# A change to a kernel

A Trainium2 kernel in raw Bass. Each change is traced through the code before it is run; then its result is given, and at the end why.

## The inputs

From the reference program:

~~~python
kernel_name = 'mk_conv_preact_d4_conv_nchw256_r4_29c0bb'
~~~

The reference program's inputs, by name, type and shape:

~~~text
x: float32 [16, 64, 16, 16]
L0_conv_od1_ca: float32 [16, 64]
L0_conv_od1_fs: float32 [64, 16]
L0_conv_od1_fc: float32 [64, 16]
L0_conv_od1_ff: float32 [64, 16]
L0_conv_od1_fw: float32 [64, 16]
L0_conv_od1_sp: float32 [1, 64, 3, 3]
L0_conv_od1_W: float32 [64, 64]
L0_conv_bn1_g: float32 [64]
L0_conv_bn1_b: float32 [64]
L0_conv_bn1_m: float32 [64]
L0_conv_bn1_v: float32 [64]
L0_conv_od2_ca: float32 [16, 64]
L0_conv_od2_fs: float32 [64, 16]
L0_conv_od2_fc: float32 [64, 16]
L0_conv_od2_ff: float32 [128, 16]
L0_conv_od2_fw: float32 [128, 16]
L0_conv_od2_sp: float32 [1, 64, 3, 3]
L0_conv_od2_W: float32 [128, 64]
L0_conv_bn2_g: float32 [128]
L0_conv_bn2_b: float32 [128]
L0_conv_bn2_m: float32 [128]
L0_conv_bn2_v: float32 [128]
L0_conv_proj_w: float32 [64, 128]
L0_conv_bn3_g: float32 [64]
L0_conv_bn3_b: float32 [64]
L0_conv_bn3_m: float32 [64]
L0_conv_bn3_v: float32 [64]
L0_conv_ca_w1: float32 [4, 64]
L0_conv_ca_w2: float32 [64, 4]
L0_conv_sa_w: float32 [1, 2, 7, 7]
L1_conv_Wk: float32 [64, 64]
L1_conv_bk: float32 [64]
L1_conv_Wq: float32 [64, 64]
L1_conv_bq: float32 [64]
L1_conv_Wv: float32 [64, 64]
L1_conv_bv: float32 [64]
L1_conv_Wr: float32 [64, 64]
L1_conv_br: float32 [64]
L1_conv_w_dw: float32 [64, 2]
L2_conv_W3: float32 [64, 64, 3, 3]
L2_conv_W1: float32 [64, 64]
L2_conv_b: float32 [64, 8]
L3_conv_w_qk: float32 [128, 64]
L3_conv_qk_g: float32 [128]
L3_conv_qk_b: float32 [128]
L3_conv_qk_m: float32 [128]
L3_conv_qk_v: float32 [128]
L3_conv_w_v: float32 [64, 64]
L3_conv_v_g: float32 [64]
L3_conv_v_b: float32 [64]
L3_conv_v_m: float32 [64]
L3_conv_v_v: float32 [64]
L3_conv_w_pe: float32 [64, 1, 5, 5]
L3_conv_pe_g: float32 [64]
L3_conv_pe_b: float32 [64]
L3_conv_pe_m: float32 [64]
L3_conv_pe_v: float32 [64]
L3_conv_w_proj: float32 [64, 64]
L3_conv_pr_g: float32 [64]
L3_conv_pr_b: float32 [64]
L3_conv_pr_m: float32 [64]
L3_conv_pr_v: float32 [64]
~~~

## The kernel

This version passes the check below. Parts that the changes do not touch are left out, as marked.

~~~python
from contextlib import ExitStack
import numpy as np
import concourse.bass as bass
from concourse import mybir
P = 128
C = 64
NB = 16
NP = NB // 2
W = 16
HW = W * W
CH = NP // 2
NG = NP // 2
GB = 2 * NG
NK = HW // P
HEADS = 8
HD = C // HEADS
AREA = 4
AP_ = HW // AREA
NT = NP * AREA
# ... lines 20 to 34 left out
BN1, BN2, BN3, BNQ, BNK, BNV, BNPE, BNPR = range(8)
PE_HALF = 8
NBN = 10
PARAM = [("g", NBN), ("b", NBN), ("m", NBN), ("v", NBN), ("bk", 1), ("br", 1), ("w0", 1), ("hb", 8), ("pe", 25), ("pe4", 10)]
def places(table):
    at, out = 0, {}
# ... lines 41 to 46 left out
HG = 4
# ... lines 48 to 52 left out
CHAIN = ([("norm", 0)] + [(n, 0) for n in ("ctx", "gate", "taps", "conv", "spread")] + [("y1",)]
         + [(n, 1) for n in ("ctx", "gate", "taps", "conv", "spread")]
         + [("y2", 0), ("y3", 0), ("y2", 1), ("y3", 1), ("mlp1",), ("mlp2",), ("h4T", 0), ("h4T", 1), ("conv7",),
            ("add", 0), ("add", 1)]
         + [("norm", 1), ("in1", 0), ("in1", 1), ("pyramid",), ("levels", 0), ("levels", 1), ("levels_T", 0),
            ("levels_T", 1), ("scores1", 0), ("scores1", 1), ("mix", 0), ("mix", 1), ("out1", 0), ("out1", 1)]
         + [("norm", 2), ("het", 0), ("het", 1)])
LAG = 3
def pos_step(j):
    return 3 if j < 2 else 2
SCHEDULE = []
for n in range(len(CHAIN) + LAG):
    if n < len(CHAIN):
        SCHEDULE.append((*CHAIN[n], 0))
    if n == CHAIN.index(("ctx", 1)):
        SCHEDULE.append(("later_weights",))
# ... lines 69 to 79 left out
class ByGroup:
    def __init__(self, groups, axis):
        self.groups, self.axis = groups, axis
    def __getitem__(self, at):
        t = at[self.axis]
        g = (t.start if isinstance(t, slice) else t) // NG
        local = slice(t.start - NG * g, t.stop - NG * g) if isinstance(t, slice) else t - NG * g
        return self.groups[g][at[:self.axis] + (local,) + at[self.axis + 1:]]
def program(nc, x_in, const_in, weight_in, param_in, out):
# ... lines 89 to 97 left out
    with ExitStack() as ctx:
# ... lines 99 to 102 left out
        psum = ctx.enter_context(nc.psum_tensor("psum", [P, 8 * 512], F32))
        def bank(n, a=0, b=512):
            return psum[:, n * 512 + a:n * 512 + b]
        X = sb("X", NP * HW).rearrange("p (t n) -> p t n", t=NP)
# ... lines 107 to 112 left out
        def wt(name):
            return weight[:, weight_at[name][0]:weight_at[name][1]]
# ... lines 115 to 121 left out
        v_pad = sb("v_pad", NP * 400).rearrange("p (t y x) -> p t y x", t=NP, y=20)
# ... lines 123 to 129 left out
        bn_s, bn_t, bn_ve = sm(NBN), sm(NBN), sm(NBN)
# ... lines 131 to 196 left out
        xn3 = take(NP * HW).rearrange("p (t n) -> p t n", t=NP)
        q3, k3 = (take(2 * 512).rearrange("p (s t m) -> p s t m", s=2, t=8) for _ in range(2))
        km = take(2 * 4 * 512).rearrange("p (s t h m) -> p s t h m", s=2, t=8, h=HG)
        va = take(NT * 144).rearrange("p (t b h e) -> p t b h e", t=NT, b=2, h=HEADS, e=9)
# ... lines 201 to 212 left out
        x_loaded = [sem(f"x_loaded{j}") for j in range(CH)]
# ... lines 214 to 218 left out
        names = ("half_ready pad_ready bn_ve_ready bn_pow_ready bias_ready bn_ready row_ready zero_ready zero3_ready diag_ready pe4_ready "
                 "xmean_ready y1_mm h1_ready y2_mm h2_ready y3_mm h3_ready max_ready mean_ready mlp1_mm mlp1_ready "
                 "mlp2_mm cag_tanh cag_ready h4_ready h4T_mm sT_part sT_ready conv7_mm map3_ready map3_mm  "
                 "k_mm  kbias_ready ek_ready ekT_mm ekT_ready xT_mm xT_ready vT_mm vT_ready qT_mm ql_ready "
# ... lines 223 to 229 stand in the diff
        (half_ready, pad_ready, bn_ve_ready, bn_pow_ready, bias_ready, bn_ready, row_ready, zero_ready, zero3_ready, diag_ready, pe4_ready,
         xmean_ready, y1_mm, h1_ready, y2_mm, h2_ready, y3_mm, h3_ready, max_ready, mean_ready, mlp1_mm, mlp1_ready,
         mlp2_mm, cag_tanh, cag_ready, h4_ready, h4T_mm, sT_part, sT_ready, conv7_mm, map3_ready, map3_mm,
         k_mm, kbias_ready, ek_ready, ekT_mm, ekT_ready, xT_mm, xT_ready, vT_mm, vT_ready, qT_mm, ql_ready,
# ... lines 234 to 240 stand in the diff
            [sem(f"{n}{i + 1}") for i in range(2)] for n in (
                "ctx_mm", "ctx_ready", "gate_mm", "gate_tanh", "gate_ready", "dyn_ready", "taps_mm", "taps_ready", "map_mm", "map_ready",
# ... lines 243 to 246 left out
        gn_mv, gn_avg, gn_var, gn_pow, gn_coef, xn_ready = (
            [sem(f"{n}_{g}") for g in range(2)] for n in ("gn_mv", "gn_avg", "gn_var", "gn_pow", "gn_coef", "xn_ready"))
        xn_flat = xn_pad.rearrange("p t y x -> p (t y x)")
        def rows_from(g, q):
            same, cross = (64 * (q // 2) + 32 * s for s in (q % 2, 1 - q % 2))
            return [(c, (NG * g) * ROWS_X + dy * (W + 2)) for c, dy in ((same, 0), (same, 1), (same, 2), (cross, 1))]
# ... lines 253 to 255 left out
        where = {}
        def claim(pe, key, sem_of_reader, value, kind="bulk"):
            n = ring[kind][claimed[kind] % len(ring[kind])]
            claimed[kind] += 1
            if n in reader:
                pe.wait_ge(*reader[n])
            reader[n] = (sem_of_reader, value)
            where[key] = n
            return n
        block = ctx.enter_context(nc.Block())
        @block.tensor
        def _(pe):
            mm, tr = nc.tensor.matmul, nc.tensor.transpose
# ... lines 269 to 294 left out
            def tap_sums(i, g):
                src = conv_in[i][0]
                pe.wait_ge(pad_ready, PADS * (i + 1))
                pe.wait_ge(dyn_ready[i], 3 * g + 1)
                pe.wait_ge(*((xn_ready[g], NG), (h1_ready, NG * (g + 1)))[i])
                n = claim(pe, ("taps", i, g), taps_ready[i], g + 1)
                for dy in range(3):
                    for tt in range(NG):
                        last = mm(bank(n, 0, HW)[32 * tt:32 * tt + 32, :], wsps[i][:, NG * g + tt, dy, :],
                                  src[:, NG * g + tt, dy * W:dy * W + HW], start=(dy == 0), stop=(dy == 2),
                                  tile_position=(0, 32 * tt))
# ... lines 306 to 334 left out
            def y2(jj, g):
                j = 2 * g + jj
                pe.wait_ge(xs_ready[1], j + 1)
                for t in (2 * j, 2 * j + 1):
                    for b in range(2):
                        n = claim(pe, ("y2", t, b), h2_ready, 2 * t + b + 1)
                        half = slice(64 * b, 64 * b + 64)
                        mm(bank(n, 0, HW), wd2[half, t, :], hs1[half, t, :], start=True, stop=True).then_inc(y2_mm, 1)
# ... lines 343 to 384 left out
            def in1(jj, g):
                j = 2 * g + jj
                ts = (2 * j, 2 * j + 1)
                pe.wait_ge(xn_ready[g], 1 * NG + 2 * jj + 2)
# ... lines 389 to 397 left out
                for key, w, mm_sem, ready in (("qT", "Wq", qT_mm, ql_ready), ("vT", "Wv", vT_mm, vT_ready)):
# ... lines 399 to 404 left out
                    last.then_inc(mm_sem, 1)
# ... lines 406 to 444 left out
            def products(t):
# ... lines 446 to 451 left out
                for s, (left, right) in enumerate(operands):
                    for k in range(NK):
                        for b in range(2):
                            half = slice(C * b, C * b + C)
# ... lines 456 to 458 left out
            def context_out(t):
# ... lines 460 to 462 left out
                for b in range(2):
                    half = slice(C * b, C * b + C)
                    last = mm(bank(n, 0, C)[half, :], ctxT[half, t, :], wr_s[half, half], start=True, stop=True,
                              tile_position=(C * b, C * b))
# ... lines 467 to 475 left out
            def out_product(t):
# ... lines 477 to 479 left out
                for b in range(2):
                    half = slice(C * b, C * b + C)
                    last = mm(bank(n, 0, HW)[half, :], mix2[half, t, 0:C], q1[half, t, :], start=True, stop=True,
                              tile_position=(C * b, C * b))
# ... lines 484 to 504 left out
            def het(jj, g, kind="bulk"):
                j = 2 * g + jj
                n = claim(pe, ("het", j), x_ready[2], 2 * j + 2, kind)
                mm(bank(n), cst("to_by_out"), X[:, 2 * j:2 * j + 2, :].rearrange("p t n -> p (t n)"), start=True, stop=False)
                pe.wait_ge(rows_ready[g], 16 * 16)
                rows = het_in[g].rearrange("p q (t y x) -> p q t y x", t=NG, y=W + 2)
                for dx in range(3):
                    for q in range(4):
                        last = mm(bank(n)[32 * q:32 * q + 32, :], hetW[:, q % 2, dx, :],
                                  rows[:, q, 2 * jj:2 * jj + 2, 0:W, dx:dx + W], start=False, stop=(dx == 2),
                                  tile_position=(0, 32 * q))
# ... lines 516 to 533 stand in the diff
                    last = tr(bank(n, a * 128, (a + 1) * 128), v_twice[:, (4 * t + a) % 8, :, :].rearrange("p r m -> p (r m)"),
                              ident)
                last.then_inc(va_mm, 1)
            def block3_pos(j, dx):
                if dx == 0:
                    pe.wait_ge(v4_ready[j % 2], 16 * 16 * (j // 2 + 1))
                    claim(pe, ("pe", j), acc_start, 2 * j + 2, "pos")
                n = where[("pe", j)]
                for c in range(4):
                    last = mm(bank(n)[32 * c:32 * c + 32, :], w4[:, c % 2, dx, :],
                              v4[:, j % 2, c, :, :, dx:dx + W], start=(dx == 0), stop=(dx == 4),
                              tile_position=(0, 32 * c))
                if dx == 4:
                    last.then_inc(pe_mm, 1)
            def scores3(t):
                j = t // 2
                if t % 2 == 0:
                    pe.wait_ge(q3_ready, j + 1)
                    pe.wait_ge(km_ready, HG * (j + 1))
                banks = [claim(pe, ("s", 4 * t + r), ssub_ready, 4 * t + r + 1, "S") for r in range(4)]
                for a2 in range(2):
                    for c in range(2):
                        a = 4 * (t % 2) + 2 * a2 + c
                        for r in range(4):
                            rows = slice(32 * r, 32 * r + 32)
                            last = mm(bank(banks[r], a2 * 256, a2 * 256 + 256)[64 * c:64 * c + 64, :],
                                      q3[rows, j % 2, a, :], km[rows, j % 2, a, :, :].rearrange("p h m -> p (h m)"),
                                      start=True, stop=True, tile_position=(32 * r, 64 * c))
                            if a2 == 1 and c == 1:
                                last.then_inc(s_mm, 1)
            def probs_T(w):
                pe.wait_ge(e3_ready, w + 1)
                n = claim(pe, ("e3T", w), e3T_ready, w + 1, "S" if w in (NT - 3, NT - 1) else "T")
# ... lines 567 to 569 left out
            def values3(w):
# ... lines 571 to 573 left out
                if r == 0:
                    pe.wait_ge(va_ready, 2 * t + 2)
                    claim(pe, ("o", t), ob_ready, t + 1, "o")
                dst = bank(where[("o", t)])[:, 0:AREA * 72].rearrange("p (a b h e) -> p a b h e", a=2, b=2, h=HEADS)
                for a2 in range(2):
                    for hp in range(2):
                        h = 4 * hh + 2 * hp
# ... lines 581 to 589 stand in the diff
                pe.wait_ge(ob_ready, t + 1)
                n = claim(pe, ("oT", t), opp_ready, t + 1, "M")
                for a2 in range(2):
                    last = tr(bank(n, a2 * 128, a2 * 128 + 128), ob[:, t % 2, a2, :], ident)
                last.then_inc(oT_mm, 1)
            def out3(t):
                pe.wait_ge(opp_ready, t + 1)
# ... lines 597 to 604 stand in the diff
                     "levels": levels1, "levels_T": levels_T, "scores1": scores1, "mix": mix1, "out1": out1, "het": het,
                     "start3": start3}
            for name, *at in SCHEDULE:
# ... lines 608 to 611 left out
            for w in range(NT + STEPS_MORE):
                t, r = divmod(w, 4)
                j, r8 = divmod(w, 8)
# ... lines 615 to 618 left out
                if 4 <= w < NT + 4:
                    values3(w - 4)
                if r == 1 and 0 <= t - 3 < NP:
# ... lines 622 to 629 stand in the diff
                    block3_v(2 * (j + 1), "M")
                if w == 1 or (1 <= j < CH and r8 == pos_step(j) - 1):
                    block3_v(2 * j + 1, "pos")
                if j < CH and 0 <= r8 - pos_step(j) < 5:
                    block3_pos(j, r8 - pos_step(j))
                if w == 1:
                    group_means(3, 1, "o")
        @block.vector
        def _(dve):
# ... lines 639 to 675 left out
            def gn_apply(l, t, dst):
                dve.wait_ge(gn_coef[t // NG], l + 1)
                src = X[:, t, :]
                if len(dst.shape) == 3:
                    src = src.rearrange("p (y x) -> p y x", y=W)
                v.tensor_scalar(dst, src, gn_rs[l][:, t:t + 1], gn_nb[l][:, t:t + 1], ALU.mult, ALU.add)\
                    .then_inc(xn_ready[t // NG], 1)
# ... lines 683 to 720 left out
            def gates(i, g):
                if i == 0 and g == 0:
# ... lines 723 to 725 left out
                    v.tensor_tensor(bn_t, par("b"), bn_t, ALU.subtract).then_inc(bn_ready, 1)
# ... lines 727 to 745 left out
            def map_input(i, g):
                xsrc, xdst = ((xn0, xs0), (h1, hs1))[i]
                for j in (2 * g, 2 * g + 1):
                    c = slice(2 * j, 2 * j + 2)
                    dve.wait_ge(map_ready[i], 2 * j + 2)
                    dve.wait_ge(*((xn_ready[g], 2 * (j % 2) + 2), (h1_ready, 2 * j + 2))[i])
                    v.scalar_tensor_tensor(out=xdst[:, c, :], in0=sp_map[i][:, c, :], scalar=1.0,
                                           in1=xsrc[:, c, W:W + HW], op0=ALU.add, op1=ALU.mult).then_inc(xs_ready[i], 1)
            def later_weights():
# ... lines 755 to 757 left out
                for at, of in ((km_s, bn_s), (km_t, bn_t)):
                    v.tensor_scalar(at, cst("headmask"), of[:, BNK:BNK + 1], None, ALU.mult).then_inc(kms_ready, 1)
                v.tensor_reduce(hb_sum, par("hb"), X_AXIS, ALU.add).then_inc(bias_ready, 1)
                v.tensor_tensor(wr_s, wt("Wr"), wt("w0_row"), ALU.mult).then_inc(row_ready, 1)
# ... lines 762 to 775 left out
            def channel_gate(g):
                dve.wait_ge(cag_tanh, g + 1)
                own = cag[:, NG * g:NG * (g + 1)]
                v.tensor_scalar(own, own, 0.5, 0.5, ALU.mult, ALU.add).then_inc(cag_ready, 1)
# ... lines 780 to 785 left out
            def map_sums(jj, g):
                j = 2 * g + jj
                dve.wait_ge(h4T_mm, j + 1)
                src = bank(where[("h4T", j)]).rearrange("p (q k b c) -> p q k b c", q=2, k=NK, b=2)
# ... lines 790 to 797 left out
            def mean4(g):
                dve.wait_ge(sT_part, 4 * (g + 1))
                own_images = sT[:, 0, :, GB * g:GB * (g + 1)]
                v.tensor_scalar(own_images, own_images, 1.0 / C, None, ALU.mult).then_inc(sT_ready, 1)
# ... lines 802 to 822 left out
            def level_max(j, s):
                c = slice(2 * j, 2 * j + 2)
                if s == 0:
                    src = xn1[:, c, :]
                    dve.wait_ge(xn_ready[j // 2], 1 * NG + 2 * (j % 2) + 2)
                else:
                    stepn = j * 2 + s - 1
                    dve.wait_ge(l_mm, stepn + 1)
                    src = bank(where[("l", stepn)]).rearrange("p (t n) -> p t n", t=2)
                step(v.tensor_reduce(lmax[s][:, c], src, X_AXIS, ALU.max))
                v.tensor_scalar(lbias[s][:, c], lmax[s][:, c], -1.0, None, ALU.mult).then_inc(lbias_ready[j // 2], 1)
            def tokens(j):
                c = slice(2 * j, 2 * j + 2)
                for key, mm_sem, dst, row, ready in (("qT", qT_mm, qT, "bq_row", ql_ready), ("vT", vT_mm, vT, "bv_row", vT_ready)):
                    dve.wait_ge(mm_sem, j + 1)
                    v.tensor_tensor(dst[:, c, :, :].rearrange("p t k c -> p (t k) c"),
                                    bank(where[(key, j)]).rearrange("p (t c) -> p t c", t=4),
                                    wt(row).unsqueeze(1).broadcast_to([P, 4, 128]), ALU.add).then_inc(ready, 1)
# ... lines 841 to 855 left out
            def scores_in(t):
# ... lines 857 to 860 left out
                v.tensor_copy(ctxT[:, t, :], bank(n, 3 * C, 4 * C)).then_inc(ctxT_ready, 1)
# ... lines 862 to 865 left out
            def mixing(j):
                c = slice(2 * j, 2 * j + 2)
                ts = (2 * j, 2 * j + 1)
# ... lines 869 to 918 left out
            def het(jj, g):
                j = 2 * g + jj
                for t in (2 * j, 2 * j + 1):
                    gn_stats(3, t, x_ready[2], t + 1)
                if jj:
# ... lines 924 to 930 stand in the diff
            def values_in(t):
                dve.wait_ge(va_mm, t + 1)
                if t == 0:
                    dve.wait_ge(zero3_ready, 7)
                src = bank(where[("va", t)]).rearrange("p (a g h d) -> p a g h d", a=AREA, g=8, h=2)
                for hh in range(2):
                    half = slice(64 * hh, 64 * hh + 64)
                    dst = va[half, 4 * t:4 * t + 4, :, :, :].rearrange("p t b (g h) e -> p t (b g) h e", h=2)
                    v.tensor_copy(dst[:, :, :, hh, 0:8], src[half, :, :, hh, :]).then_inc(va_ready, 1)
            def tap(t, i):
                dy, dx = DVE_TAPS[i]
                win = v_pad[:, t, dy:dy + W, dx:dx + W]
                a = acc[:, t % 4, :].rearrange("p (y x) -> p y x", y=W)
                if i == 0:
                    dve.wait_ge(pe_mm, t // 2 + 1)
                    q = t % 2
                    prev = bank(where[("pe", t // 2)], q * HW, (q + 1) * HW).rearrange("p (y x) -> p y x", y=W)
                    done_sem = acc_start
                else:
                    if i == 1:
                        dve.wait_ge(acc_start, t + 1)
                    else:
                        dve.wait_ge(acc_step, (ND - 1) * 2 * (t // 2) + 2 * (i - 2) + t % 2 + 1)
                    prev, done_sem = a, acc_step
                v.scalar_tensor_tensor(out=a, in0=win, scalar=pe_w[:, 5 * PE_ROWS + i:5 * PE_ROWS + i + 1], in1=prev,
                                       op0=ALU.mult, op1=ALU.add).then_inc(done_sem, 1)
            def softmax_max(w):
                dve.wait_ge(s_mm, w + 1)
                src = bank(where[("s", w)]).rearrange("p (h m) -> p h m", h=HEADS)
                v.tensor_reduce(smax[:, w, :], src, X_AXIS, ALU.max).then_inc(smax_ready, 1)
            def softmax_in(w):
                src = bank(where[("s", w)]).rearrange("p (h m) -> p h m", h=HEADS)
# ... lines 963 to 968 left out
            def normalise(t):
# ... lines 970 to 972 left out
                src = bank(where[("o", t)], 0, AREA * 72).rearrange("p (g h e) -> p g h e", g=4, h=HEADS)
                v.reciprocal(orec[:, t, :, :], src[:, :, :, 8]).then_inc(orec_ready, 1)
# ... lines 975 to 978 left out
            def add_pos(t):
                dve.wait_ge(oT_mm, t + 1)
                dve.wait_ge(acc_step, (ND - 1) * 2 * (t // 2 + 1) - 1 + t % 2)
# ... lines 982 to 985 left out
            def add_out3(t):
# ... lines 987 to 990 left out
                v.scalar_tensor_tensor(out=yout[:, t % 4, :], in0=bank(where[("y3out", t)], 0, HW),
                                       scalar=bn_s[:, BNPR:BNPR + 1], in1=X[:, t, :], op0=ALU.mult, op1=ALU.add)\
# ... lines 993 to 1001 left out
            for w in range(NT + STEPS_MORE):
                t, r = divmod(w, 4)
                j, r8 = divmod(w, 8)
                if r == 0 and 0 <= t - 2 < NP:
                    normalise(t - 2)
                if r == 0 and 0 <= t - 4 < NP:
                    add_out3(t - 4)
                if r == 2 and 0 <= t - 3 < NP:
                    add_pos(t - 3)
                if 1 <= j < CH and r8 == pos_step(j):
                    values_in(2 * j + 1)
                if w < NT:
                    softmax_max(w)
                for jj in range(CH):
                    i = w - 8 * jj - 6 - pos_step(jj)
# ... lines 1017 to 1023 left out
                if r8 == 7 and j + 1 < CH:
# ... lines 1025 to 1028 left out
        def _(act):
            a = nc.scalar
            def gates(i, g):
                act.wait_ge(gate_mm[i], g + 1)
                n_gates = (4, 6)[i]
                a.activation((gate1, gate2)[i][:, :, NG * g:NG * (g + 1)],
                             bank(where[("gate", i, g)], 0, n_gates * NG).rearrange("p (k t) -> p k t", k=n_gates),
                             ACT.Tanh, scale=0.5).then_inc(gate_tanh[i], 1)
# ... lines 1037 to 1040 left out
            def input_gate(i, g):
                for t in range(NG * g, NG * (g + 1)):
                    act.wait_ge(map_mm[i], t + 1)
                    a.activation(sp_map[i][:, t, :], bank(where[("map", i, t)], 0, HW), ACT.Tanh,
                                 scale=0.5).then_inc(map_ready[i], 1)
            def silu1(g):
                act.wait_ge(dyn_ready[0], 3 * (g + 1))
                for t in range(NG * g, NG * (g + 1)):
                    act.wait_ge(y1_mm, t // 2 + 1)
                    q = t % 2
                    a.activation(h1[:, t, W:W + HW], bank(where[("y1", t // 2)], q * HW, (q + 1) * HW), ACT.Silu,
                                 scale=sa1[:, 0, t:t + 1], bias=bn_t[:, BN1:BN1 + 1], accum_out=hsum1[:, t:t + 1])\
                        .then_inc(h1_ready, 1)
            def silu2(jj, g):
                act.wait_ge(dyn_ready[1], 3 * (g + 1))
                for t in (4 * g + 2 * jj, 4 * g + 2 * jj + 1):
                    for b in range(2):
                        act.wait_ge(y2_mm, 2 * t + b + 1)
                        a.activation(h2[:, t, b, :], bank(where[("y2", t, b)], 0, HW), ACT.Silu,
                                     scale=sa2[:, b, t:t + 1], bias=bn_t[:, BN2:BN2 + 1]).then_inc(h2_ready, 1)
            def silu3(jj, g):
                for t in (4 * g + 2 * jj, 4 * g + 2 * jj + 1):
                    act.wait_ge(y3_mm, t + 1)
                    a.activation(h3[:, t, :], bank(where[("y3", t)], 0, HW), ACT.Silu, scale=bn_s[:, BN3:BN3 + 1],
                                 bias=bn_t[:, BN3:BN3 + 1], accum_out=hsum3[:, t:t + 1]).then_inc(h3_ready, 1)
            def het_out(jj, g):
                j = 2 * g + jj
                act.wait_ge(bias_ready, 2)
                act.wait_ge(het_mm, j + 1)
# ... lines 1070 to 1076 left out
            def second_scaled(jj, g):
                if g == 1:
                    act.wait_ge(cag_ready, 2)
                    for t in (NG + 2 * jj, NG + 2 * jj + 1):
                        a.activation(h4[:, t, :], h3[:, t, :], ACT.Copy, scale=cag[:, t:t + 1]).then_inc(h4_ready, 1)
# ... lines 1082 to 1085 left out
            def exp_keys(j):
                act.wait_ge(kbias_ready, j + 1)
                for q in range(2):
                    t = 2 * j + q
                    a.activation(ek[:, t, :], bank(where[("k", j)], q * HW, (q + 1) * HW), ACT.Exp,
                                 bias=kbias[:, t:t + 1], accum_out=ksum[:, t:t + 1]).then_inc(ek_ready, 1)
            def copy_T(key, mm_sem, step, j, dst, ready):
                act.wait_ge(mm_sem, step + 1)
                a.activation(dst[:, :, 2 * j:2 * j + 2, :].rearrange("p k t c -> p t k c"),
                             bank(where[(*key, step)]).rearrange("p (t k c) -> p t k c", t=2, k=NK), ACT.Copy)\
                    .then_inc(ready, 1)
            def exp_level(j, s):
# ... lines 1098 to 1100 left out
                for q in range(2):
                    t = 2 * j + q
                    if s == 0:
                        src = xn1[:, t, :]
                    else:
                        src = bank(where[("l", j * 2 + s - 1)], q * HW, (q + 1) * HW)
# ... lines 1107 to 1123 left out
            def channel_softmax(t):
                act.wait_ge(arec_ready, t + 1)
                for s in range(3):
                    last = a.activation(att[:, t, s, :], bank(where[("a", t)], s * C, (s + 1) * C), ACT.Exp, scale=lrec[:, t, s:s + 1],
                                        bias=abias[:, t, s:s + 1], accum_out=asum[:, t, s:s + 1])
# ... lines 1129 to 1152 left out
            def block3_q(j):
                act.wait_ge(q3_mm, j + 1)
                if j >= 2:
# ... lines 1156 to 1172 stand in the diff
                             ACT.Copy, scale=cst("headmask")[:, h:h + 1]).then_inc(km_ready, 1)
            def exp3(u):
                act.wait_ge(ssub_ready, u + 1)
                if u >= NE:
                    act.wait_ge(e3T_mm, u - NE + 1)
                a.activation(e3[:, u % NE, :], s_sub[:, u % NE, :], ACT.Exp, scale=HD ** -0.5).then_inc(e3_ready, 1)
            def probs_out(u):
                act.wait_ge(e3T_mm, u + 1)
                if u >= NE:
# ... lines 1182 to 1188 stand in the diff
                for q in blocks:
                    for s, (c, at) in enumerate(rows_from(g, q)):
                        act.dma_start(het_in[g][32 * s:32 * s + 32, q, 0:SPAN_X], xn_flat[c:c + 32, at:at + SPAN_X])\
# ... lines 1192 to 1201 left out
            for w in range(NT + 2):
                j, r8 = divmod(w, 8)
                if w >= 2:
                    probs_out(w - 2)
# ... lines 1206 to 1215 stand in the diff
                        masked_keys(j + 1, h)
        @block.gpsimd
        def _(pool):
            g_ = nc.gpsimd
            g_.memset(half_neg, -0.5).then_inc(half_ready, 1)
            def zero_pads(i):
                for g in range(2):
                    ts = slice(NG * g, NG * (g + 1))
                    rows = (xn0, h1)[i][:, ts, :].rearrange("p t (y x) -> p t y x", x=W)
                    g_.memset(rows[:, :, 0:W + 2:W + 1, :], 0.0).then_inc(pad_ready, 1)
                    g_.memset(wsps[i][:, ts, :, 6:32], 0.0).then_inc(pad_ready, 1)
                    g_.memset(taps_x[i][g][:, :, 0:W + 2:W + 1], 0.0).then_inc(pad_ready, 1)
            def zero_borders():
                g_.memset(xn_pad[:, :, 0:18:17, :], 0.0).then_inc(zero_ready, 1)
                g_.memset(xn_pad[:, :, 1:17, 0:18:17], 0.0).then_inc(zero_ready, 1)
                for a in (0, 18):
                    g_.memset(v_pad[:, :, a:a + 2, :], 0.0).then_inc(zero3_ready, 1)
                    g_.memset(v_pad[:, :, 2:18, a:a + 2], 0.0).then_inc(zero3_ready, 1)
            def gn_power(l, g):
                pool.wait_ge(gn_var[g], l + 1)
                c = slice(4 * g, 4 * g + 4)
# ... lines 1237 to 1246 left out
            g_.tensor_scalar(pe_w, par("pe"), bn_s[:, BNPE:BNPE + 1], None, ALU.mult).then_inc(diag_ready, 1)
            pool.wait_ge(diag_ready, 1)
            pool.wait_ge(const_loaded, 16)
            for h in range(2):
                c = slice(5 * h, 5 * h + 5)
                g_.tensor_scalar(pe4_w[:, c], par("pe4")[:, c], bn_s[:, PE_HALF + h:PE_HALF + h + 1], None, ALU.mult)\
# ... lines 1253 to 1259 left out
            pool.wait_ge(xn_ready[1], 3 * NG)
            g_.memset(va.rearrange("p t b h e -> p (t b h e)"), 0.0).then_inc(zero3_ready, 1)
            gn_power(3, 0)
            for hh in range(2):
                pool.wait_ge(zero3_ready, 5 + hh)
                half = slice(64 * hh, 64 * hh + 64)
                ones = va[half, :, :, :, :].rearrange("p t b (g h) e -> p (t b g) h e", h=2)
                g_.memset(ones[:, :, hh, 8], 1.0).then_inc(zero3_ready, 1)
            pool.wait_ge(zero3_ready, 7)
            def shifted_input(t):
# ... lines 1270 to 1276 stand in the diff
                    at = 4 * (t % 2)
                    for r in range(2):
                        g_.tensor_copy(v_twice[:, at:at + 4, r, :].rearrange("p t (y x) -> p t y x", y=4),
                                       v_pad[:, t, 2:18, 2:18].rearrange("p (t y) x -> p t y x", t=4))\
                            .then_inc(twice_ready, 1)
# ... lines 1282 to 1285 left out
            for j in range(CH):
                if j + 1 < CH:
                    values_twice(j + 1)
        @block.sync
        def _(sp):
            def load_x(j):
                sp.dma_start(X[:, 2 * j:2 * j + 2, :], x_dram[:, 2 * j:2 * j + 2, :]).then_inc(x_loaded[j], 16)
            load_x(0)
            sp.dma_start(param, param_in).then_inc(param_loaded, 16)
            load_x(1)
            head = const_at["pairavg"][1]
            sp.dma_start(const[:, 0:head], const_in[:, 0:head]).then_inc(pairavg_loaded, 16)
            cut = weight_at["K7"][0]
            sp.dma_start(weight[:, 0:cut], weight_in[:, 0:cut]).then_inc(w_early, 16)
            load_x(2)
            load_x(3)
            sp.dma_start(const[:, head:const_n], const_in[:, head:const_n]).then_inc(const_loaded, 16)
            sp.dma_start(weight[:, cut:weight_n], weight_in[:, cut:weight_n]).then_inc(w_late, 16)
            def rows_of_groups(g, blocks):
                sp.wait_ge(xn_ready[g], 3 * NG)
                for q in blocks:
                    for s, (c, at) in enumerate(rows_from(g, q)):
# ... lines 1308 to 1314 stand in the diff
                    for s in range(PE_ROWS):
                        sp.dma_start(v4[32 * s:32 * s + 32, j % 2, c, :, :, :],
                                     v_pad[32 * c:32 * c + 32, 2 * j:2 * j + 2, s:s + W, :]).then_inc(v4_ready[j % 2], 16)
            rows_of_groups(0, (0, 1))
            rows_of_groups(1, (0, 1))
            sp.wait_ge(x_ready[1], NP)
# ... lines 1321 to 1323 left out
            for t in range(NP):
                if t % 2 == 0 and t // 2 + 3 < CH:
                    shifted_values(t // 2 + 3)
                sp.wait_ge(yout_ready, t + 1)
                sp.dma_start(out_dram[:, t, :], yout[:, t % 4, :]).then_inc(stored[t % 4], 16)
            for r in range(4):
                sp.wait_ge(stored[r], 16 * NP // 4)
def two(w):
    k, m = w.shape
    out = np.zeros((2 * k, 2 * m), np.float32)
    out[:k, :m] = w
    out[k:, m:] = w
    return out
def pack(table, parts):
    at, n = places(table)
# ... lines 1339 to 1386 left out
def layout(i):
    def col(a):
        return np.tile(np.asarray(a).reshape(-1, 1), (P // np.asarray(a).size, 1))
    def row(a):
        return np.broadcast_to(np.tile(np.asarray(a), 2), (P, P))
# ... lines 1392 to 1400 left out
    y, x = np.divmod(np.arange(HW), W)
    ky, kx = y[:, None] - y[None] + 3, x[:, None] - x[None] + 3
    beyond = (ky < 0) | (ky > 6) | (kx < 0) | (kx > 6)
    k7 = i["L0_conv_sa_w"][0][:, np.clip(ky, 0, 6), np.clip(kx, 0, 6)].copy()
    k7[:, beyond] = 0.0
    k7 = k7.reshape(2, NK, P, HW).transpose(2, 1, 0, 3).reshape(P, -1)
    def het_rows(p):
        outs = np.arange(p, C, 2)
        same, cross = (np.asarray(BY_GROUP)[32 * s:32 * s + 32] for s in (p, 1 - p))
        rows = np.zeros((4, 32, 3, 32), np.float32)
        rows[:3] = i["L2_conv_W3"][outs][:, same].transpose(2, 1, 3, 0)
        rows[3, :, 1] = i["L2_conv_W1"][outs][:, cross].T
        return rows.reshape(P, 3 * 32)
    weight = pack(WEIGHT, {
        "ca1": two(i[o1 + "ca"].T), "gates1": np.concatenate([two(i[o1 + k].T) for k in ("fs", "fc", "ff", "fw")], 1),
        "sp1": by_row(i[o1 + "sp"]), "W1": two(i[o1 + "W"].T),
        "ca2": two(i[o2 + "ca"].T), "gates2": np.concatenate(gates2, 1),
        "sp2": by_row(i[o2 + "sp"]), "W2": np.tile(i[o2 + "W"].T, (2, 1)),
        "proj": i["L0_conv_proj_w"].T, "caw1": two(i["L0_conv_ca_w1"].T), "caw2": two(i["L0_conv_ca_w2"].T), "K7": k7,
        "Wk": two(i["L1_conv_Wk"].T), "Wq": two(i["L1_conv_Wq"].T), "Wv": two(i["L1_conv_Wv"].T),
        "Wr": two(i["L1_conv_Wr"].T), "bv_row": row(i["L1_conv_bv"]), "bq_row": row(i["L1_conv_bq"]),
# ... lines 1422 to 1428 stand in the diff
        cols += [i[f"L3_conv_{n}_{k}"] for n in ("v", "pe", "pr")]
        pe = i["L3_conv_pe_" + k]
        return np.concatenate([col(a) for a in cols + [pe[:32], pe[32:]]], 1)
    pe4 = i["L3_conv_w_pe"].reshape(2, 32, 5, 5)[:, :, :PE_ROWS].transpose(2, 1, 0, 3).reshape(P, 10)
    param = pack(PARAM, {
        **{k: norms(k) for k in "gbmv"}, "bk": col(i["L1_conv_bk"]), "br": col(i["L1_conv_br"]),
        "w0": col(i["L1_conv_w_dw"][:, 0]), "hb": np.tile(i["L2_conv_b"], (2, 1)),
        "pe": np.tile(i["L3_conv_w_pe"].reshape(C, 25), (2, 1)),
        "pe4": pe4})
    return weight, param
def kernel(**inputs):
    import concourse.bacc as bacc
    from concourse.bass_utils import run_bass_kernel_spmd
    i = in_order({k: np.asarray(a) for k, a in inputs.items()})
    const = constants()
    weight, param = layout(i)
    arrays = {"x": np.ascontiguousarray(i["x"]), "const_in": const, "weight_in": weight,
              "param_in": param}
    nc = bacc.Bacc("TRN2", target_bir_lowering=False, num_devices=1)
    args = [nc.dram_tensor(n, a.shape, mybir.dt.from_np(a.dtype), kind="ExternalInput").ap()
            for n, a in arrays.items()]
    out = nc.dram_tensor("out", (NB, C, W, W), mybir.dt.float32, kind="ExternalOutput").ap()
# ... lines 1451 to 1453 left out
~~~

## The check

Each version is built for the chip and then run in the instruction-level simulator with its race detector on. The run must end, and the outputs must be finite and agree with the reference within bounds. A version can fail by a data race, a semaphore race, a deadlock, NaN or inf, wrong values, a read of memory that it has not written, or a refusal by the build. The simulator fills memory that was never written with NaN and refuses most reads of bytes that still belong to an earlier tile.

## Change 1, to the kernel above

~~~diff
--- before.py
+++ after.py
@@ -223,7 +223,7 @@
                  " qsub_ready qexp_ready   qsm_ready q_mm q_ready "
                  "lT_mm lT_ready l_mm  a_mm ctxT_ready "
                  "amax_ready arec_ready att_ready cw_mm mix_ready y1out_mm  "
-                 "het_mm q3_mm q3_ready k3_mm k3_ready km_ready kms_ready v3_mm v3_ready twice_ready va_mm va_ready pe_mm acc_start acc_step "
+                 "het_mm q3_mm q3_ready kv3_mm k3_ready km_ready kms_ready v3_ready twice_ready va_mm va_ready pe_mm acc_start acc_step "
                  "s_mm smax_ready ssub_ready e3_ready e3T_mm e3T_ready o_mm orec_ready ob_ready oT_mm opp_ready "
                  "y3out_mm xt_ready yout_ready dve_small").split()
         S = {n: sem(n) for n in names}
@@ -234,7 +234,7 @@
          qsub_ready, qexp_ready, qsm_ready, q_mm, q_ready,
          lT_mm, lT_ready, l_mm, a_mm, ctxT_ready,
          amax_ready, arec_ready, att_ready, cw_mm, mix_ready, y1out_mm,
-         het_mm, q3_mm, q3_ready, k3_mm, k3_ready, km_ready, kms_ready, v3_mm, v3_ready, twice_ready, va_mm, va_ready, pe_mm, acc_start, acc_step,
+         het_mm, q3_mm, q3_ready, kv3_mm, k3_ready, km_ready, kms_ready, v3_ready, twice_ready, va_mm, va_ready, pe_mm, acc_start, acc_step,
          s_mm, smax_ready, ssub_ready, e3_ready, e3T_mm, e3T_ready, o_mm, orec_ready, ob_ready, oT_mm, opp_ready,
          y3out_mm, xt_ready, yout_ready, dve_small) = (S[n] for n in names)
         (ctx_mm, ctx_ready, gate_mm, gate_tanh, gate_ready, dyn_ready, taps_mm, taps_ready, map_mm, map_ready, xs_ready) = (
@@ -516,18 +516,27 @@
                 last.then_inc(het_mm, 1)
             ring.update(S=[0, 1, 2, 3], T=[4], M=[5], pos=[6], o=[7])
             claimed.update(S=0, T=0, M=0, pos=0, o=0)
-            def block3_in(j, which, kind="M"):
+            def queries3(j, kind="M"):
                 pe.wait_ge(xn_ready[j // 2], 3 * NG + 2 * (j % 2) + 2)
-                key, w, mm_sem, ready, v = {"q": ("q3", "qW", q3_mm, q3_ready, j + 1),
-                                            "k": ("k3", "kW", k3_mm, k3_ready, j),
-                                            "v": ("v3", "vW", v3_mm, v3_ready, j + 1)}[which]
-                if which == "k" and j == 0:
-                    ready, v = km_ready, HG
-                n = claim(pe, (key, j), ready, v, kind)
-                mm(bank(n), wt(w), xn3[:, 2 * j:2 * j + 2, :].rearrange("p t n -> p (t n)"), start=True, stop=True)\
-                    .then_inc(mm_sem, 1)
+                n = claim(pe, ("q3", j), q3_ready, j + 1, kind)
+                mm(bank(n), wt("qW"), xn3[:, 2 * j:2 * j + 2, :].rearrange("p t n -> p (t n)"), start=True, stop=True)\
+                    .then_inc(q3_mm, 1)
+            def keys_values(ts, at_k, at_v):
+                src = xn3[:, ts, :].rearrange("p t n -> p (t n)")
+                for b in range(2):
+                    own, other = (slice(C * s, C * s + C) for s in (b, 1 - b))
+                    mm(at_v[other, :], wt("vW")[own, own], src[own, :], start=True, stop=True, tile_position=(C * b, C * (1 - b)))
+                    last = mm(at_k[own, :], wt("kW")[own, own], src[own, :], start=True, stop=True, tile_position=(C * b, C * b))
+                last.then_inc(kv3_mm, 1)
+            def first_keys_values():
+                pe.wait_ge(xn_ready[0], 3 * NG + 2)
+                k, v = claim(pe, ("k3", 0), km_ready, HG, "M"), claim(pe, ("v3", 0), v3_ready, 1, "o")
+                keys_values(slice(0, 2), bank(k), bank(v))
+            def keys_values_of(t):
+                pe.wait_ge(xn_ready[t // NG], 3 * NG + t % NG + 1)
+                n = claim(pe, ("kv3", t), k3_ready, t - 1, "M")
+                keys_values(slice(t, t + 1), bank(n, 0, HW), bank(n, HW, 2 * HW))
             def block3_v(t, kind):
-                pe.wait_ge(v3_ready, t // 2 + 1)
                 pe.wait_ge(twice_ready, 2 * (t + 1))
                 n = claim(pe, ("va", t), va_ready, 2 * t + 2, kind)
                 for a in range(AREA):
@@ -581,9 +590,9 @@
                         at = (2 * a2 + hp) * 128
                         for c in range(2):
                             half = slice(64 * c, 64 * c + 64)
-                            last = mm(dst[half, a2, b, h:h + 2, :].rearrange("p h e -> p (h e)"),
+                            last = mm(dst[half, a2, 1 - b, h:h + 2, :].rearrange("p h e -> p (h e)"),
                                       e3T[:, w % NE, at + 64 * c:at + 64 * c + 64],
-                                      va[:, 4 * t + 2 * a2 + c, b, h:h + 2, :].rearrange("p h e -> p (h e)"),
+                                      va[:, 4 * t + 2 * a2 + c, 1 - b, h:h + 2, :].rearrange("p h e -> p (h e)"),
                                       start=True, stop=True)
                 last.then_inc(o_mm, 1)
             def back3(t):
@@ -597,8 +606,8 @@
                 n = claim(pe, ("y3out", t), yout_ready, t + 1, "M" if t < NP - 2 else "S")
                 mm(bank(n, 0, HW), wt("pW"), opp[:, t % 2, :], start=True, stop=True).then_inc(y3out_mm, 1)
             def start3():
-                for which, kind in (("k", "M"), ("v", "o"), ("q", "pos")):
-                    block3_in(0, which, kind)
+                first_keys_values()
+                queries3(0, "pos")
             steps = {"norm": group_means, "ctx": context, "gate": gates, "taps": tap_sums, "conv": shift_taps,
                      "y1": y1, "y2": y2, "y3": y3, "mlp1": channel_mlp1,
                      "mlp2": channel_mlp2, "h4T": tokens4, "conv7": conv7, "add": add0, "in1": in1, "pyramid": pyramid,
@@ -622,8 +631,10 @@
                     back3(t - 3)
                 if r == 3 and 0 <= t - 3 < NP:
                     out3(t - 3)
-                if j + 1 < CH and r8 in (0, 2, 4):
-                    block3_in(j + 1, "vkq"[r8 // 2])
+                if j + 1 < CH and r8 in (0, 2):
+                    keys_values_of(2 * (j + 1) + r8 // 2)
+                if j + 1 < CH and r8 == 4:
+                    queries3(j + 1)
                 if w == 0:
                     block3_v(0, "M")
                 if r8 == 6 and j + 1 < CH:
@@ -924,7 +935,7 @@
                     gn_aggr(3, g)
             def first_keys():
                 dve.wait_ge(kms_ready, 2)
-                dve.wait_ge(k3_mm, 1)
+                dve.wait_ge(kv3_mm, 1)
                 for h in range(HG):
                     v.tensor_scalar(km[:, 0, :, h, :], bank(where[("k3", 0)]).rearrange("p (t m) -> p t m", t=8),
                                     km_s[:, h:h + 1], km_t[:, h:h + 1], ALU.mult, ALU.add).then_inc(km_ready, 1)
@@ -1156,17 +1167,17 @@
                     act.wait_ge(s_mm, 8 * (j - 1))
                 a.activation(q3[:, j % 2, :, :].rearrange("p t m -> p (t m)"), bank(where[("q3", j)]), ACT.Identity,
                              scale=bn_s[:, BNQ:BNQ + 1], bias=bn_t[:, BNQ:BNQ + 1]).then_inc(q3_ready, 1)
-            def block3_k(j):
-                act.wait_ge(k3_mm, j + 1)
-                a.activation(k3[:, j % 2, :, :].rearrange("p t m -> p (t m)"), bank(where[("k3", j)]), ACT.Identity,
-                             scale=bn_s[:, BNK:BNK + 1], bias=bn_t[:, BNK:BNK + 1]).then_inc(k3_ready, 1)
-            def block3_v(j):
-                act.wait_ge(v3_mm, j + 1)
-                a.activation(v_pad[:, 2 * j:2 * j + 2, 2:18, 2:18],
-                             bank(where[("v3", j)]).rearrange("p (t y x) -> p t y x", t=2, y=W), ACT.Identity,
+            def block3_v(ts, src):
+                a.activation(v_pad[:, ts, 2:18, 2:18], src.rearrange("p (t y x) -> p t y x", y=W, x=W), ACT.Identity,
                              scale=bn_s[:, BNV:BNV + 1], bias=bn_t[:, BNV:BNV + 1]).then_inc(v3_ready, 1)
+            def keys_values_of(t):
+                act.wait_ge(kv3_mm, t)
+                n = where[("kv3", t)]
+                block3_v(slice(t, t + 1), bank(n, HW, 2 * HW))
+                a.activation(k3[:, t // 2 % 2, 4 * (t % 2):4 * (t % 2) + 4, :].rearrange("p t m -> p (t m)"), bank(n, 0, HW),
+                             ACT.Identity, scale=bn_s[:, BNK:BNK + 1], bias=bn_t[:, BNK:BNK + 1]).then_inc(k3_ready, 1)
             def masked_keys(j, h):
-                act.wait_ge(k3_ready, j)
+                act.wait_ge(k3_ready, 2 * j)
                 if j >= 2:
                     act.wait_ge(s_mm, 8 * (j - 1))
                 a.activation(km[:, j % 2, :, h, :], k3[:, j % 2, :, :],
@@ -1182,7 +1193,8 @@
                     act.wait_ge(o_mm, u - NE + 1)
                 a.activation(e3T[:, u % NE, :], bank(where[("e3T", u)]), ACT.Copy).then_inc(e3T_ready, 1)
             def start3():
-                block3_v(0)
+                act.wait_ge(kv3_mm, 1)
+                block3_v(slice(0, 2), bank(where[("v3", 0)]))
                 block3_q(0)
             def rows_of_groups(g, blocks):
                 act.wait_ge(xn_ready[g], 3 * NG)
@@ -1206,10 +1218,8 @@
                 if w < NT:
                     exp3(w)
                 if j + 1 < CH:
-                    if r8 == 0:
-                        block3_v(j + 1)
-                    if r8 == 2:
-                        block3_k(j + 1)
+                    if r8 in (0, 2):
+                        keys_values_of(2 * (j + 1) + r8 // 2)
                     if r8 == 4:
                         block3_q(j + 1)
                     for h in {3: (0,), 4: (1,), 5: (2,), 6: (3,)}.get(r8, ()):
@@ -1270,7 +1280,7 @@
                 pool.wait_ge(xn_ready[t // NG], 3 * NG + t % NG + 1)
                 g_.tensor_scalar(X[:, t, :], X[:, t, :], bn_t[:, BNPR:BNPR + 1], None, ALU.add).then_inc(xt_ready, 1)
             def values_twice(j):
-                pool.wait_ge(v3_ready, j + 1)
+                pool.wait_ge(v3_ready, 2 * j + 1)
                 if j:
                     pool.wait_ge(va_mm, 2 * j)
                 for t in (2 * j, 2 * j + 1):
@@ -1308,7 +1318,7 @@
                         sp.dma_start(het_in[g][32 * s:32 * s + 32, q, 0:SPAN_X], xn_flat[c:c + 32, at:at + SPAN_X])\
                             .then_inc(rows_ready[g], 16)
             def shifted_values(j):
-                sp.wait_ge(v3_ready, j + 1)
+                sp.wait_ge(v3_ready, 2 * j + 1)
                 if j >= 2:
                     sp.wait_ge(pe_mm, j - 1)
                 for c in range(4):
@@ -1422,7 +1432,7 @@
         "w0_row": row(i["L1_conv_w_dw"][:, 0]), "w1_row": row(i["L1_conv_w_dw"][:, 1]),
         "hetW": np.concatenate([het_rows(p) for p in range(2)], 1),
         "qW": two(i["L3_conv_w_qk"][:C].T), "kW": two(i["L3_conv_w_qk"][C:].T), "vW": two(i["L3_conv_w_v"].T),
-        "pW": two(i["L3_conv_w_proj"].T)})
+        "pW": np.roll(two(i["L3_conv_w_proj"].T), C, 0)})
     def norms(k):
         qk = i["L3_conv_qk_" + k]
         cols = [i[f"L0_conv_bn{n}_{k}"] for n in (1, 2, 3)] + [qk[:C], qk[C:]]
~~~

### Trace

1. The hunks in order.
- Semaphore lists: `k3_mm` and `v3_mm` merge into `kv3_mm`.
- PE: `block3_in` becomes `queries3`, `keys_values`, `first_keys_values`, `keys_values_of`. V goes to the other partition half. For t ≥ 2, K and V share one "M" bank (5), columns 0:256 and 256:512. PE's `block3_v` loses its `v3_ready` wait.
- `values3`: index `b` becomes `1 - b` in `dst` and `va`.
- `start3`: k in bank 5, v in bank 7, q in bank 6, as before.
- PE loop: `keys_values_of` at r8 = 0, 2 and `queries3` at r8 = 4.
- DVE `first_keys` waits on `kv3_mm` ≥ 1.
- ACT: `block3_v(ts, src)`, `keys_values_of(t)`, and `masked_keys` waits on `k3_ready` ≥ 2j.
- Pool `values_twice` and SP `shifted_values` wait on `v3_ready` ≥ 2j+1.
- Host: `pW` is rolled by C = 64 rows.

2. The four matmuls of `keys_values`, in issue order, as (row tile, column tile).
- b = 0: V (0, 64) writes `at_v[64:128]`, then K (0, 0) writes `at_k[0:64]`.
- b = 1: V (64, 0) writes `at_v[0:64]`, then K (64, 64) writes `at_k[64:128]`.

The tile rows match the start partition of `src[own]` and `wt(..)[own, own]`. The tile columns match the output's start partition. lhsT is 64×64. N is 512 in the first call and 256 later, so each output fits in one bank. These operands are legal.

3. First call: `keys_values(slice(0, 2), bank(k), bank(v))` with k = 5, v = 7. In bank 7, row tile 0 writes quadrants 2–3 and row tile 64 writes quadrants 0–1. In bank 5, row tile 0 writes quadrants 0–1 and row tile 64 writes quadrants 2–3. Each bank × quadrant has one row tile. The passing `context_out` has this shape too, with `tile_position=(C * b, C * b)`. The measured collision in the Trainium skill's page "PSUM — Partial Sum Buffer" is per bank × quadrant, and here the two row tiles are in different quadrants.

4. Later calls, t = 2..7: `keys_values(slice(t, t + 1), bank(n, 0, HW), bank(n, HW, 2 * HW))`, with n = 5 for both.
- mm1: row tile 0, bank 5, quadrants 2–3, columns 256:512.
- mm2: row tile 0, bank 5, quadrants 0–1, columns 0:256.
- mm3: row tile 64, bank 5, quadrants 0–1, columns 256:512.
- mm4: row tile 64, bank 5, quadrants 2–3, columns 0:256.

Do two row tiles write one bank × quadrant with nothing between them? mm2 and mm3 are adjacent, sit in row tiles 0 and 64, and both write bank 5, quadrants 0–1. mm1 and mm4 do the same in quadrants 2–3. The only semaphore operation in the function is `last.then_inc(kv3_mm, 1)` after mm4, and there is no wait inside the loop. The Trainium skill's page "TensorE: Matmul & The Clock Gate" says matmuls start and end in program order, but those in distinct row groups run concurrently, a few ns apart at start. The PSUM page says different row tiles may not access one bank at the same time and that software must synchronise them. It also says that two such writes into one bank × quadrant raise a collision, and that a different address in the same bank × quadrant still collides. Disjoint columns therefore do not help. The passing code keeps row tiles apart on purpose: `scores3` claims four banks, `banks[r]` for row tile 32r, and `y2` claims a bank per half. This is a PSUM bank conflict, first at w = 0, t = 2, and again on every later call.

5. Written-bits in bank 5. Each matmul has `start=True, stop=True`. mm3 clears the bits of quadrants 0–1 after mm2, which leaves the data in place, and nothing accumulates afterwards. The values would survive this on its own.

6. Counts of `kv3_mm`. It reaches 1 after the first call, 2 after t = 2, 4 after t = 4 and 7 after t = 7, so its value is t after tile t. ACT's `act.wait_ge(kv3_mm, t)` matches. The increment sits on mm4, the last matmul to complete. DVE's `first_keys` and ACT's `start3` both wait for 1 and read banks 5 and 7, which are different banks.

7. Counts of `k3_ready`. It is incremented once per t ≥ 2, giving t − 1 after tile t. `claim(pe, ("kv3", t), k3_ready, t - 1, "M")` records 1 for t = 2 and 6 for t = 7. ACT reads V first and K second from bank 5, and its queue is strict FIFO, so the K increment releases the bank. `masked_keys(j, h)` needs tiles 2j and 2j+1, and after t = 2j+1 the count is 2j. That gives 2 for j = 1 and 6 for j = 3, which agrees with `act.wait_ge(k3_ready, 2 * j)`.

8. Counts of `v3_ready`. It is 1 after `start3` and t after tile t. Pair j is complete at 2j+1: 1, 3, 5, 7. Both new waits use 2j+1. The removed PE wait is covered, since `twice_ready` ≥ 2(t+1) comes from `values_twice`, which waits on `v3_ready` itself. The claim on bank 7 keeps `v3_ready` ≥ 1.

9. Reuse of `k3`. Tile t writes slot `t // 2 % 2`, rows 4(t%2):4(t%2)+4, which is 4×64 = 256 elements and matches `bank(n, 0, HW)`. Pair 3 (t = 6, w = 16) overwrites slot 1, which `masked_keys(1, 3)` last read on ACT at w = 6. This write now comes at r8 = 0 instead of 2. Does anything order it? PE's `scores3(2)` waits on `km_ready` ≥ 8. Its place relative to w = 16 lies in lines left out. ACT runs `exp3(8..16)` before it, and these depend on those scores through `ssub_ready`, which orders the write.

10. Deadlock in ring "M". At w = 0, `keys_values_of(2)` waits on `km_ready` ≥ 4, as the old v claim did. `block3_v(0, "M")` then waits on `k3_ready` ≥ 1, produced by ACT at w = 0 after `exp3(0)`, and on `twice_ready` ≥ 2. At w = 2, t = 3 waits on `va_ready` ≥ 2. At w = 4, `queries3(1)` waits on `k3_ready` ≥ 2 from ACT at w = 2. At w = 6, `block3_v(2)` needs `values_twice(1)`, which needs `v3_ready` ≥ 3 (ACT at w = 2) and `va_mm` ≥ 2 (w = 1). Every producer shown comes earlier than its waiter.

11. The swap of halves. V of image b now lands on half 1−b of `v_pad`, so `va` holds it at index 1−b, which `values3` now reads. `dst` also uses 1−b, so `ob`, its transpose and `acc` are all swapped alike. The norm parameters are tiled over both halves by `col` and `pe` by `np.tile`, so they do not change. `np.roll(two(..), C, 0)` sends contraction rows 64:128 (image 0) to outputs 0:64, which undoes the swap. The arithmetic is consistent on the printed lines, and the definition of `b` in `values3` is left out.

12. Weighing. The counts, the ring and the values close in steps 5–11. The fault of step 4 remains: row tiles 0 and 64 write bank 5 in the same quadrants, back to back, with no wait. It is in the instruction stream on every schedule and is met at t = 2. The forecast is a failure by PSUM bank conflict. A pass would require the race detector to accept queue order across row tiles.

Verdict before the run: it fails with a data race (chance of passing: 22 in 100).

### Result

The version failed with a data race.

~~~text
PsumBankConflict: PSUM bank conflict (core 0): PE WRITE(psum) and the earlier PE WRITE(psum) both use PSUM bank 5, partitions 0-31, and nothing orders them: the earlier instruction is PE instruction #618 and engine PE is only synchronized with PE instructions through #600. PSUM collision: two Tensor Engine matmuls from different row tiles (stationary operands at SBUF partitions 0 and 64, tiling mode 64x64) write the same PSUM bank quadrant (partitions 0-63 and 0-63) without ordering. The PE array runs different row tiles of one tiling mode concurrently; on trn2 this is NRT error 1004 (PSUM_COLLISION) at 4 or more fp32 columns per matmul and silently wrong sums at 1-2 columns.
Prior Instruction I-1001 :  PE Matmult out=[dt.float32@psum_set+2560:[[4096, 64], [1, 256]]] in=[dt.float32@region_set+512:[[33300, 64], [1, 256]], dt.float32@weight_set+4204:[[4588, 64], [1, 64]]] start_tensor_calc=True stop_tensor_calc=True tile_size=(64, 64) tile_position=(0, 0) 
Current Instruction I-1002 :  PE Matmult out=[dt.float32@psum_set+2816:[[4096, 64], [1, 256]]] in=[dt.float32@region_set+2131712:[[33300, 64], [1, 256]], dt.float32@weight_set+298028:[[4588, 64], [1, 64]]] start_tensor_calc=True stop_tensor_calc=True tile_size=(64, 64) tile_position=(64, 0) 
~~~

## Trying a fix

Step 4 found this fault. Message instructions I-1001 and I-1002 are its mm2 and mm3: tile_position (0, 0) at psum_set+2560, K columns, and (64, 0) at +2816, V columns, of bank 5. A completion wait between the row tiles keeps the shared bank.

~~~diff
--- before.py
+++ after.py
@@ -526,7 +526,9 @@
                 for b in range(2):
                     own, other = (slice(C * s, C * s + C) for s in (b, 1 - b))
+                    if b:
+                        pe.wait_ge(kv3_mm, 2 * ts.stop - 3)
                     mm(at_v[other, :], wt("vW")[own, own], src[own, :], start=True, stop=True, tile_position=(C * b, C * (1 - b)))
-                    last = mm(at_k[own, :], wt("kW")[own, own], src[own, :], start=True, stop=True, tile_position=(C * b, C * b))
-                last.then_inc(kv3_mm, 1)
+                    mm(at_k[own, :], wt("kW")[own, own], src[own, :], start=True, stop=True, tile_position=(C * b, C * b))\
+                        .then_inc(kv3_mm, 1)
             def first_keys_values():
                 pe.wait_ge(xn_ready[0], 3 * NG + 2)
@@ -936,5 +938,5 @@
             def first_keys():
                 dve.wait_ge(kms_ready, 2)
-                dve.wait_ge(kv3_mm, 1)
+                dve.wait_ge(kv3_mm, 2)
                 for h in range(HG):
                     v.tensor_scalar(km[:, 0, :, h, :], bank(where[("k3", 0)]).rearrange("p (t m) -> p t m", t=8),
@@ -1172,5 +1174,5 @@
                              scale=bn_s[:, BNV:BNV + 1], bias=bn_t[:, BNV:BNV + 1]).then_inc(v3_ready, 1)
             def keys_values_of(t):
-                act.wait_ge(kv3_mm, t)
+                act.wait_ge(kv3_mm, 2 * t)
                 n = where[("kv3", t)]
                 block3_v(slice(t, t + 1), bank(n, HW, 2 * HW))
@@ -1194,5 +1196,5 @@
                 a.activation(e3T[:, u % NE, :], bank(where[("e3T", u)]), ACT.Copy).then_inc(e3T_ready, 1)
             def start3():
-                act.wait_ge(kv3_mm, 1)
+                act.wait_ge(kv3_mm, 2)
                 block3_v(slice(0, 2), bank(where[("v3", 0)]))
                 block3_q(0)
~~~

The wait counts the b = 0 K matmul, so row tile 0 has finished both writes before row tile 64 starts. Each call now adds 2: the first wait is 1 with readers at 2, and tile t waits for 2t - 1 with its reader at 2t. No wait depends on a later engine. The main risks are a missed count and a fault in the k3 reuse or the swapped halves that the early stop hid. Chance of passing: 80 in 100.

The patched version passed the check.

The pass confirms that a completion wait between the row tiles cures the fault, with the doubled `kv3_mm` counts; the patched version was not run on a chip. K and V still share bank 5, but the overlap of the two row tiles is given up. The first call waits too, although its two banks do not need it. Separate K and V banks for t ≥ 2, as `first_keys_values` claims, could keep that overlap.

## Why change 1 failed

The rule comes from the Trainium skill's page "PSUM — Partial Sum Buffer": different row tiles of one tiling mode may not write one bank × quadrant at once, other columns of that bank do not help, and software has to order them. The old `block3_in` kept to it with one untiled matmul per claimed bank.

A chip would be harmed too: at 256 columns per matmul, both the page and the message give error 1004.

The trace in hindsight. Step 4 decided it, by listing row tile, bank, quadrant and columns for each matmul in issue order.

Step 9's order through `scores3` and `ssub_ready` rested on left-out lines, and step 11 on the left-out definition of `b`. The patched version leaves both as they were, and its pass shows no fault in either.

The first result settles the doubt of step 12: the detector does not accept queue order across row tiles of one tiling mode on one bank × quadrant. The patched version keeps the step 3 layout, two row tiles in different quadrants of one bank, though with a wait between them. The failing run stopped before it could test the per-tile counts of steps 6–8. The patched run went through those of `k3_ready` and `v3_ready` unchanged, while `kv3_mm` now counts 2t after tile t in place of step 6's t. No second fault showed.

To carry over. When a change packs the outputs of tiled matmuls into one PSUM bank, list row tile, bank and quadrant for each matmul in issue order. Two different row tiles of one tiling mode on one bank × quadrant need a wait or an explicit drain between them, or separate banks or quadrants, even at disjoint columns.
